# A change to a kernel

A Trainium2 kernel in raw Bass. Each change is traced through the code before it is run; then its result is given, and at the end why.

## The inputs

From the reference program:

~~~python
kernel_name = 'mk_seq_preln_d1_jaxref_r4_c6da50'
_drawn_inputs = setup_inputs
def setup_inputs(seed: int=0):
    np.random.seed(seed)
    _w = jnp.asarray
    def _L0_attn_setup():
        import jax, jax.numpy as jnp
        import numpy as np
        B, T, D = (4, 1024, 256)
        HD = 64
        H = D // HD
        C = 64
        key = jax.random.key(seed)
        k1, k2, k3 = jax.random.split(key, 3)
        out = jax.random.normal(k1, (B, T, D), jnp.float32)
        W_write = jax.random.normal(k2, (D, D), jnp.float32) * 0.03
        W_read = jax.random.normal(k3, (D, D), jnp.float32) * 0.03
        decay = jnp.full((H,), 4.6, jnp.float32)
        log_alpha = jnp.log(jnp.full((H,), 0.03, jnp.float32))
        return {'out': out, 'W_write': W_write, 'W_read': W_read, 'decay': decay, 'log_alpha': log_alpha}
    _L0_attn_in = _L0_attn_setup()
    def _L0_ffn_setup():
        import jax, jax.numpy as jnp
        import numpy as np
        NUM_EXPERTS = 8
        TOP_K = 2
        key = jax.random.key(seed)
        ks = jax.random.split(key, 6)
        B, S, D, F = (2, 512, 256, 1024)
        E = NUM_EXPERTS
        sd = 1.0 / np.sqrt(D)
        sf = 1.0 / np.sqrt(F)
        return {'x': jax.random.normal(ks[0], (B, S, D), dtype=jnp.float32), 'gate_w': jax.random.normal(ks[1], (E, D), dtype=jnp.float32) * sd, 'w1': jax.random.uniform(ks[2], (F, E, D), dtype=jnp.float32, minval=-sd, maxval=sd), 'b1': jax.random.uniform(ks[3], (E, F), dtype=jnp.float32, minval=-sd, maxval=sd), 'w2': jax.random.uniform(ks[4], (D, E, F), dtype=jnp.float32, minval=-sf, maxval=sf), 'b2': jax.random.uniform(ks[5], (E, D), dtype=jnp.float32, minval=-sf, maxval=sf)}
    _L0_ffn_in = _L0_ffn_setup()
    _d = {'L0_attn_out': _L0_attn_in['out'], 'L0_attn_W_write': _L0_attn_in['W_write'], 'L0_attn_W_read': _L0_attn_in['W_read'], 'L0_attn_decay': _L0_attn_in['decay'], 'L0_attn_log_alpha': _L0_attn_in['log_alpha'], 'L0_ffn_gate_w': _L0_ffn_in['gate_w'], 'L0_ffn_w1': _L0_ffn_in['w1'], 'L0_ffn_b1': _L0_ffn_in['b1'], 'L0_ffn_w2': _L0_ffn_in['w2'], 'L0_ffn_b2': _L0_ffn_in['b2']}
    _x0 = _d['L0_attn_out']
    _d['L0_attn_out'] = jax.random.normal(jax.random.fold_in(jax.random.key(seed), 1), (2, 2048, 256), dtype=_x0.dtype)
    del _x0
    return _d
def setup_inputs(seed=0):
    import zlib
    import numpy as np
    out = dict(_drawn_inputs(seed))
    spreads = {'L0_attn_decay': (4.599999904632568, 0.2), 'L0_attn_log_alpha': (-3.5065579414367676, 0.2)}
    factors = {'L0_ffn_b1': 8.0, 'L0_ffn_b2': 8.0}
    for name, (base, spread) in spreads.items():
        noise = np.random.default_rng([zlib.crc32(name.encode()), seed]).standard_normal(out[name].shape)
        drawn = base * np.exp(spread * noise) if base else spread * noise
        out[name] = jnp.asarray(drawn.astype(out[name].dtype))
    for name, factor in factors.items():
        out[name] = (out[name] * factor).astype(out[name].dtype)
    return out
~~~

## The kernel

This version passes the check below. Parts that the changes do not touch are left out, as marked.

~~~python
from contextlib import ExitStack
import numpy as np
import concourse.bass as bass
from concourse import mybir
F32 = mybir.dt.float32
F16 = mybir.dt.float16
BF16 = mybir.dt.bfloat16
I32 = mybir.dt.int32
U32 = mybir.dt.uint32
ALU = mybir.AluOpType
ACT = mybir.ActivationFunctionType
AX = mybir.AxisListType
P = 128
B, T, D = 2, 2048, 256
H, HD = 4, 64
E, F = 8, 1024
KD = D // P
MF = F // P
NCH = T // P
TOK = B * T
EPS = 1e-5
TILE = 256
SQ = 32
NQ = P // SQ
CAP = TILE + TOK
HALF = TILE // 2
NW = -(-(2 * TOK - E * (TILE - 1)) // TILE)
NN = (2 * TOK - NW * TILE + E * (HALF - 1)) // HALF
NT = NW + NN
ROW = D + E + 1
# ... lines 31 to 36 left out
LAG = 5
ROWS = 4
# ... lines 39 to 59 stand in the diff
def constants():
    c = np.zeros((P, NCONST), np.float32)
    p = np.arange(P)[:, None]
    f = np.arange(P)[None, :]
    def put(name, value):
        a, w = CONST[name]
        c[:, a:a + w] = value
# ... lines 67 to 75 left out
    put("padtoken", TOK + 2 * p + np.arange(2)[None, :])
    put("padrow", (E - 1) * CAP + 2 * p + np.arange(2)[None, :])
    put("place", P * np.arange(2)[None, :] + p)
# ... lines 79 to 85 stand in the diff
        def sb(name, shape, dt=F32):
            return ctx.enter_context(nc.sbuf_tensor(name, shape, dt))
        def sem(name):
            return ctx.enter_context(nc.semaphore(name))
# ... lines 90 to 94 left out
        def const_of(name, rows=P):
            a, w = CONST[name]
            return consts[0:rows, a:a + w]
        ident = const_of("ident")
        before = const_of("before")
        before16 = sb("before16", [P, P], BF16)
        ones16 = sb("ones16", [P, P], BF16)
# ... lines 102 to 114 left out
        warm = sb("warm", [P, 1])
        zcol = sb("zcol", [P, B * KD, 1])
        base = sb("base", [P, E])
# ... lines 118 to 124 stand in the diff
        zrow = compare[:, 0:2 * D]
        tab_i = sb("tab_i", [P, 2 * NT], I32)
        tile_row_i = tab_i[:, 0:NT]
        tile_exp_i = tab_i[:, NT:2 * NT]
# ... lines 129 to 135 left out
        at = [0]
# ... lines 137 to 154 left out
        row = row_words.rearrange("p (s b w) -> p s b w", s=ROWS, b=2)
        ww_words = row_words[:, 0:KD * D]
        end_one = at[0]
        at[0] = 0
# ... lines 159 to 162 left out
        h_hi = carve(4 * TILE).bitcast(F16).rearrange("p (s w) -> p s w", s=4)
# ... lines 164 to 174 left out
        by_batch = lambda v: v.rearrange("p (b e) -> p b e", b=B)
# ... lines 176 to 182 left out
        logit = by_batch(small(B * E))
        top = by_batch(small(B * 8))
        top_at = by_batch(small(B * 8, U32))
        shifted = by_batch(small(B * E))
        masked = by_batch(small(B * E))
        esum, rsum = small(B), small(B)
        slot_i = small(ROWS * B * 2, I32).rearrange("p (s w) -> p s w", s=ROWS)
        slots = by_batch(small(B * E))
        assert small_at[0] <= 188
# ... lines 192 to 197 stand in the diff
        ps_mT = psum[:, 1, :].rearrange("p (b k t) -> p b k t", b=2, k=KD)
        ps_rank = psum[:, 7, 0:B * E].rearrange("p (b e) -> p b e", b=B)
        ps_total = psum[:, 7, B * E:B * E + E]
# ... lines 201 to 208 left out
        const_in = sem("const_in")
        decay_in = sem("decay_in")
        proj_in = sem("proj_in")
        read_in = sem("read_in")
        gate_in = sem("gate_in")
        setup_act = sem("setup_act")
        setup_dve = sem("setup_dve")
# ... lines 216 to 218 left out
        row_out = [sem(f"row_out{s}") for s in range(ROWS)]
        x1_out = [sem(f"x1_out{s}") for s in range(2)]
        zrow_out = sem("zrow_out")
        S = {n: sem(n) for n in (
# ... lines 223 to 229 left out
        early_done = sem("early_done")
        wide_done = sem("wide_done")
        half_done = sem("half_done")
        table_step = sem("table_step")
        pad_out = sem("pad_out")
        padrow_done = sem("padrow_done")
        pad_sent = sem("pad_sent")
# ... lines 237 to 243 stand in the diff
        def active(n, lag):
            return 0 <= n - lag < NCH
        def reached(eng, name, n):
            if n >= 0:
                eng.wait_ge(S[name], n + 1)
# ... lines 249 to 251 left out
        def scattered(eng, m):
            if m >= 0:
                eng.wait_ge(row_out[m % ROWS], 64 * (m // ROWS + 1))
# ... lines 255 to 271 left out
        def came(eng, name, i):
            if i >= 0:
                eng.wait_ge(S2[name], i + 1)
# ... lines 275 to 286 left out
        def _(sp):
# ... lines 288 to 302 left out
            def step(n):
# ... lines 304 to 368 left out
        def _(pool):
# ... lines 370 to 377 left out
            def step(n):
                par = n % 2
                for lag, moments, ve, rs, shift, got, mid, end, last, used, ago in (
# ... lines 381 to 384 left out
                    if active(n, lag):
# ... lines 386 to 393 left out
                        pool.tensor_tensor(shift, shift, rs, ALU.mult).then_inc(S[last], 1)
                if active(n, 5):
# ... lines 396 to 398 left out
                    for b in range(B):
                        for k in range(2):
                            at_bk = slot_i[:, m % ROWS, 2 * b + k:2 * b + k + 1]
                            pool.indirect_dma_start(
                                out=sent, out_offset=bass.IndirectOffsetOnAxis(ap=at_bk, axis=0),
                                in_=row[:, m % ROWS, b, :], in_offset=None).then_inc(row_out[m % ROWS], 16)
                if n == 2:
# ... lines 406 to 408 left out
                    for c in range(2):
                        pool.indirect_dma_start(
# ... lines 411 to 418 stand in the diff
                    pool.wait_ge(x1_out[1], 16 * 5)
                if i == NE:
                    stored(pool)
                in_tile(pool, i)
                if i > 0:
                    pool.wait_ge(added, 16 * UNIT[i])
                for u in units(i):
                    came(pool, "ybias_done", u)
                    at_u = tile_in[:, u % 8, E:E + 1].bitcast(I32)
# ... lines 428 to 434 stand in the diff
        def _(a):
            for src, dst in ((decay, gam), (log_alpha, alphas)):
                a.dma_start(dst[:, 0:H], src.rearrange("(a h) -> a h", a=1).to_broadcast([P, H])).then_inc(decay_in, 16)
            a.wait_ge(decay_in, 32)
            a.activation(gam[:], gam[:], ACT.Exp, scale=-1.0).then_inc(setup_act, 1)
# ... lines 440 to 443 left out
            a.activation(decayK[:], lng[:, 0:H], ACT.Exp, scale=const_of("left")).then_inc(setup_act, 1)
# ... lines 445 to 448 left out
            a.activation(decayC[:], lng[:, H:H + KD], ACT.Exp, scale=float(P)).then_inc(setup_act, 1)
# ... lines 450 to 454 left out
            def split_high(j):
                a.wait_ge(w_in[j % 4], 16 * (j // 4 + 1))
                reached(a, "wlo_done", j - AHEAD)
                a.activation(halves[:, j * 2 * PIECE:j * 2 * PIECE + PIECE], weights[:, (j + AHEAD) * PIECE:(j + AHEAD + 1) * PIECE],
                             ACT.Copy, scale=WSCALE).then_inc(S["whi_done"], 1)
            def normed_transposed(m):
                reached(a, "mT_ps", m)
                reached(a, "logit_ps", m - 1)
                a.activation(xmT.rearrange("p b k t -> p (b k t)"), ps_mT.rearrange("p b k t -> p (b k t)"),
                             ACT.Copy).then_inc(S["mT_done"], 1)
            def high_tile(i):
# ... lines 466 to 468 left out
                a.activation(turned[:, i % 2, 0, :, 0:n].rearrange("p k (g t) -> p k g t", t=SQ),
                             tileT[:, 0:KD * n].rearrange("p (g k t) -> p k g t", k=KD, t=SQ),
                             ACT.Copy).then_inc(S2["thi_done"], 1)
# ... lines 472 to 477 stand in the diff
                    a.wait_ge(setup_dve, 14)
                scattered(a, m - ROWS)
# ... lines 480 to 542 left out
            def step(n):
                if 1 < n <= NCH + 1:
                    last_column(n - 1)
                if active(n, 1):
                    chunk_high(n - 1)
                for j in splits(n)[0:1]:
                    split_high(j)
                if active(n, 1):
                    chunk_residual(n - 1)
                if active(n, 5):
                    exponential(n - 5)
                if 1 <= n < NCH:
                    chunk_keys(n - 1)
                for j in splits(n)[1:2] if len(splits(n)) > 2 else ():
                    split_high(j)
                if active(n, 2):
                    chunk_values(n - 2)
                if active(n, 4):
                    normed_transposed(n - 4)
                for j in splits(n)[2:] if len(splits(n)) > 2 else splits(n)[1:]:
                    split_high(j)
                if active(n, 0):
                    chunk_normalise(n)
                if n == NCH + 1:
# ... lines 567 to 572 stand in the diff
            chunk_high(1)
            a.wait_ge(setup_act, 6)
# ... lines 575 to 583 left out
            def gelu(g):
                i = GROUP_TILE[g]
                came(a, "h_ps", g)
                if g == GROUP[i]:
                    came(a, "prep_done", i)
                if g == 0:
                    reached(a, "read_ps", NCH - 1)
                    reached(a, "state_ps", NCH - 2)
                came(a, "split_done", g - 2)
                n = rows_of(i)
                per = 2 * TILE // n
                for m in range(per):
                    mm = per * (g - GROUP[i]) + m
                    last = a.activation(act[:, g % 2, m * n:(m + 1) * n], ps_h[:, g % 2, m * n:(m + 1) * n],
                                        ACT.Gelu_apprx_tanh, scale=1.0 / WSCALE, bias=b1_cur[:, i % 2, mm:mm + 1])
                last.then_inc(S2["act_done"], 1)
            def gated_bias(i):
                came(a, "prep_done", i)
                a.wait_ge(b2_in[i % 2], 16 * (i // 2 + 1))
                added_unit(a, UNIT[i + 1] - 5)
# ... lines 604 to 624 stand in the diff
                if g - 3 == GROUP[i + 1] - 2:
                    gated_bias(i)
        @block.vector
        def _(v):
            v.memset(ones16[:], 1.0).then_inc(setup_dve, 1)
            def split_low(j):
                reached(v, "whi_done", j)
                v.scalar_tensor_tensor(out=halves[:, j * 2 * PIECE + PIECE:(j + 1) * 2 * PIECE],
                                       in0=weights[:, (j + AHEAD) * PIECE:(j + AHEAD + 1) * PIECE], scalar=WSCALE,
                                       in1=halves[:, j * 2 * PIECE:j * 2 * PIECE + PIECE], op0=ALU.mult,
                                       op1=ALU.subtract).then_inc(S["wlo_done"], 1)
# ... lines 636 to 641 left out
            def largest(m):
                reached(v, "logit_done", m)
                for b in range(B):
# ... lines 645 to 651 stand in the diff
                last.then_inc(S["top_at_done"], 1)
            def choose(m):
                reached(v, "top_at_done", m)
                v.tensor_tensor(pick[:], const_of("experts").unsqueeze(1).unsqueeze(1).to_broadcast([P, B, 2, E]),
                                top_at[:, :, 0:2].unsqueeze(3).to_broadcast([P, B, 2, E]),
# ... lines 657 to 668 stand in the diff
                v.tensor_tensor(slots, ps_rank, base[:].unsqueeze(1).to_broadcast([P, B, E]),
                                ALU.add).then_inc(S["slots_done"], 1)
                reached(v, "esum_done", m)
                v.reciprocal(rsum, esum).then_inc(S["rsum_done"], 1)
                reached(v, "slots_done", m)
                v.tensor_tensor(base[:], ps_total, base[:], ALU.add).then_inc(S["base_done"], 1)
                v.tensor_tensor(picked[:], pick[:], slots.unsqueeze(2).to_broadcast([P, B, 2, E]),
                                ALU.mult).then_inc(S["picked_done"], 1)
                reached(v, "rsum_done", m)
                reached(v, "masked_done", m)
                scattered(v, m - ROWS)
                v.tensor_tensor(row[:, m % ROWS, :, D:D + E], masked, rsum.unsqueeze(2).to_broadcast([P, B, E]),
                                ALU.mult).then_inc(S["gates_done"], 1)
                v.tensor_copy(row[:, m % ROWS, :, ROW - 1].bitcast(I32),
                              token_i[:, 2 * m:2 * m + 2]).then_inc(S["token_done"], 1)
                reached(v, "picked_done", m)
                with nc.allow_low_precision(reason="whole numbers below 2**24"):
                    v.tensor_reduce(slot_i[:, m % ROWS], picked[:].rearrange("p b k e -> p (b k) e"), AX.X,
                                    ALU.add).then_inc(S["slot_i_done"], 1)
# ... lines 688 to 703 left out
            def logits(m):
                reached(v, "logit_ps", m)
                reached(v, "top_at_done", m - 1)
                v.tensor_copy(logit, ps_logit).then_inc(S["logit_done"], 1)
# ... lines 708 to 752 left out
            def step(n):
# ... lines 754 to 798 left out
            def link(ins):
                count[0] += 1
                ins.then_inc(table_step, 1)
# ... lines 802 to 813 stand in the diff
                link(v.tensor_reduce(ends, c4, AX.X, ALU.add))
            def early_count():
                reached(v, "base_done", NCH - LAG - 1)
# ... lines 817 to 823 stand in the diff
                c5 = cmp[:, 0:NE * E].rearrange("p (t e) -> p t e", t=NE)
                spread = ends.unsqueeze(1).to_broadcast([P, NE, E])
                link(v.tensor_tensor(c5, tileno.unsqueeze(2).to_broadcast([P, NE, E]), spread, ALU.is_ge))
                v.tensor_reduce(t_exp[:, t], c5, AX.X, ALU.add)
                v.tensor_tensor(spare, ends, tiles, ALU.subtract)
                c6 = cmp2[:, 0:NE * E].rearrange("p (t e) -> p t e", t=NE)
# ... lines 830 to 836 left out
                link(v.scalar_tensor_tensor(out=t_start[:, t], in0=t_off[:, t], scalar=float(TILE), in1=t_base[:, t],
                                            op0=ALU.mult, op1=ALU.add))
                v.scalar_tensor_tensor(out=firsts, in0=firsts, scalar=float(TILE), in1=const_of("region"),
                                       op0=ALU.mult, op1=ALU.add)
# ... lines 841 to 907 stand in the diff
                came(v, "act_done", GROUP[max(i - 1, 0)] - 1)
                v.tensor_copy(b1_cur[:, i % 2], b1T[:].rearrange("p e m -> p (e m)")[:, bass.ds(e * MF, MF)])
                in_tile(v, i)
                came(v, "yout_done", UNIT[i + 1] - 9)
                for u in units(i):
                    own = tile_in[:, u % 8, bass.ds(e, 1)]
# ... lines 914 to 920 stand in the diff
                came(v, "gate_done", i)
# ... lines 922 to 924 left out
                last.then_inc(S2["prep_done"], 1)
            def turn(i):
                v.wait_ge(rows_ld[i % 2], 16 * NQ * (i // 2 + 1))
                came(v, "tlo_done", i - 1)
                w = slice(0, KD * rows_of(i))
                v.transpose(tileT[:, w], tile_rows[:, i % 2, w]).then_inc(S2["turned_done"], 1)
            def low_tile(i):
                came(v, "thi_done", i)
                n = rows_of(i)
                view = lambda part: turned[:, i % 2, part, :, 0:n].rearrange("p k (g t) -> p k g t", t=SQ)
# ... lines 935 to 944 stand in the diff
                came(v, "yout_done", UNIT[i + 1] - 1)
                came(v, "l2_done", GROUP[i + 1] - 1)
                for u in units(i):
                    v.scalar_tensor_tensor(out=yout[:, u % 4], in0=ps_y[u % 4][:, 1],
                                           scalar=gate_scaled[:, u % 8:u % 8 + 1], in1=yout[:, u % 4], op0=ALU.mult,
                                           op1=ALU.add).then_inc(S2["ylow_done"], 1)
                for u in units(i):
                    came(v, "ylow_done", u)
                    v.scalar_tensor_tensor(out=yout[:, u % 4], in0=ps_y[u % 4][:, 0],
                                           scalar=gate_scaled[:, u % 8:u % 8 + 1], in1=yout[:, u % 4], op0=ALU.mult,
                                           op1=ALU.add).then_inc(S2["ybias_done"], 1)
            def forget():
                v.wait_ge(setup_act, 1)
                v.tensor_scalar(gam[:], gam[:], 1.0, None, ALU.add).then_inc(setup_dve, 1)
                v.wait_ge(setup_dve, 2)
                v.reciprocal(gam[:], gam[:]).then_inc(setup_dve, 1)
            def spread_heads():
                for got, table in ((1, alphas), (2, lng)):
                    v.wait_ge(setup_act, got)
                    for side in range(2):
                        rows = slice(side * HD, (side + 1) * HD)
# ... lines 966 to 1027 left out
            chunk_queries(1)
            for j in splits(2):
# ... lines 1030 to 1084 stand in the diff
            def keep_warm(times):
                for _ in range(times):
# ... lines 1087 to 1115 left out
            def rank(m):
                reached(pe, "mask_done", m)
                if m == 0:
                    pe.wait_ge(setup_dve, 18)
# ... lines 1120 to 1129 stand in the diff
                if m != 1:
                    reached(pe, "queries_done", m - 1)
# ... lines 1132 to 1159 left out
            def reads(m):
# ... lines 1161 to 1168 left out
                for b in range(B):
                    for k in range(KD):
                        for side in range(2):
                            h = 2 * k + side
                            pe.matmul(ps_read[side * HD:(side + 1) * HD, b, k], vals[:, b, h * HD:(h + 1) * HD],
                                      scores[:, b, side, k], start=(b == 0 and k == 0), stop=True,
                                      skip_group_check=True)
# ... lines 1176 to 1193 left out
            def step(n):
                if active(n, 1):
                    turn_chunk(n - 1)
                if active(n, 3):
                    project(n - 3)
                if active(n, 4):
                    turn_normed(n - 4)
                if active(n, 2):
                    values(n - 2)
                if active(n, 2):
                    weigh(n - 2)
                if active(n, 5):
                    rank(n - 5)
                if 2 <= n <= NCH:
                    states(n - 2)
                if active(n, 4):
                    score_experts(n - 4)
                if active(n, 2):
                    reads(n - 2)
# ... lines 1213 to 1225 left out
            def w2_of(e, m):
                both_halves = halves[:, bass.ds(e * EW + (2 * (2 + m // 4) * PIECE + m % 4 * D), 2 * PIECE)]
# ... lines 1228 to 1234 stand in the diff
                for n, e in enumerate(got):
                    e_of[i + n] = e
            def pair(f, z):
# ... lines 1238 to 1252 left out
                for r in range(4):
                    if f is not None:
# ... lines 1255 to 1260 left out
                        if r == 3:
                            last.then_inc(S2["h_ps"], 1)
                    if z is not None:
# ... lines 1264 to 1270 left out
                        at = slice(mm * cols + c * P, mm * cols + (c + 1) * P)
                        pe.matmul(to, h_hi[:, z % 4, at], w2_of(e_of[t], m), start=(m == 0), stop=(m == MF - 1),
                                  skip_group_check=True)
                        last = pe.matmul(to[:, 0], h_lo[:, z % 4, at], w2_of(e_of[t], m)[:, 0], start=False,
                                         stop=(m == MF - 1), skip_group_check=True)
# ... lines 1276 to 1297 stand in the diff
                pair(g if g < NG else None, g - 3)
def kernel(L0_attn_out, L0_attn_W_write, L0_attn_W_read, L0_attn_decay, L0_attn_log_alpha,
# ... lines 1300 to 1326 left out
~~~

## The check

Each version is built for the chip and then run in the instruction-level simulator with its race detector on. The run must end, and the outputs must be finite and agree with the reference within bounds. A version can fail by a data race, a semaphore race, a deadlock, NaN or inf, wrong values, a read of memory that it has not written, or a refusal by the build. The simulator fills memory that was never written with NaN and refuses most reads of bytes that still belong to an earlier tile. The race detector takes semaphore waits and drains, with what follows from them, as order. Queue order serves between TensorE's matmuls and transposes, except in the row-tile case below; on another engine it does not order a compute instruction's write after an earlier compute instruction's read, whatever the distance. It also counts as data races, when nothing orders them, two engines on one PSUM bank and 32-partition quadrant, reads included; two matmuls from different row tiles of one tiling mode into one bank and quadrant; and two Pool instructions in which different Q7 cores both read or both write the same 16 partitions, the cores being counted from each operand's start partition. A wait on an engine's compute instruction covers its earlier compute instructions. Most reads of SBUF or PSUM bytes last written under another tensor's name are refused, padding included.

## Change 1, to the kernel above

~~~diff
--- before.py
+++ after.py
@@ -39,21 +39,36 @@
 PACED = 5
 PIECES = (0, 0, 1, 3, 3, 3, 3, 3, 2, 2, 2, 2, 2, 2, 2, 2)
 assert sum(PIECES) == NPIECE
-NE = 4
+NE = 6
 NF = NW - NE
-WIDE = [i < NE or i == NT - 1 or (i % 2 == 0 and i != NT - 2) for i in range(NT)]
-assert NF == NN and sum(WIDE) == NW
+NX = max(NF, NN)
+LATE = NCH - 2
+HELPED = range(4, 20)
+WIDE = [i <= NE or i == NT - 1 or (i > NE + 2 and i % 2 == 1 and i < NT - 3) for i in range(NT)]
+assert sum(WIDE) == NW and sum(WIDE[:NE + 2]) == NE + 1
+LATE_WIDE = [i for i in range(NE, NT) if WIDE[i]]
+NARROW = [i for i in range(NE, NT) if not WIDE[i]]
 GROUP = [sum(4 if w else 2 for w in WIDE[:i]) for i in range(NT + 1)]
 UNIT = [sum(2 if w else 1 for w in WIDE[:i]) for i in range(NT + 1)]
 NG = GROUP[NT]
 GROUP_TILE = [i for i in range(NT) for _ in range(GROUP[i], GROUP[i + 1])]
 STARTS = {GROUP[i]: i for i in range(2, NT)}
 UNIT_TILE = [i for i in range(NT) for _ in range(UNIT[i], UNIT[i + 1])]
+def runs(places):
+    found, n = [], 0
+    while n < len(places):
+        stride = places[n + 1] - places[n] if n + 1 < len(places) else 1
+        k = n + 1
+        while k < len(places) and places[k] - places[k - 1] == stride:
+            k += 1
+        found.append((slice(places[n], places[k - 1] + 1, stride), slice(n, k)))
+        n = k
+    return found
 CONST = {}
 _at = 0
 for _name, _width in (("ident", P), ("before", P), ("gap", P), ("index", P), ("left", 1), ("experts", E),
                       ("region", E), ("token", 2 * NCH), ("padtoken", 2), ("padrow", 2), ("place", 2), ("step", TOK // TILE),
-                      ("half", TOK // HALF), ("upto", E * E), ("tile", NF)):
+                      ("half", TOK // HALF), ("upto", E * E), ("tile", NX)):
     CONST[_name] = (_at, _width)
     _at += _width
 NCONST = _at
@@ -79,7 +94,7 @@
     put("step", np.arange(TOK // TILE)[None, :] * TILE)
     put("upto", (np.arange(E)[None, :] <= np.arange(E)[:, None]).reshape(1, -1))
     put("half", np.arange(TOK // HALF)[None, :] * HALF)
-    put("tile", np.arange(NF)[None, :])
+    put("tile", np.arange(NX)[None, :])
     return c
 def build(nc, x, w_write, w_read, decay, log_alpha, gate_w, experts, b1, b2, const, out):
     with ExitStack() as ctx:
@@ -118,7 +133,7 @@
         token_i = sb("token_i", [P, 2 * NCH], I32)
         pad = sb("pad", [P, 2, ROW])
         padrow_i = sb("padrow_i", [P, 2], I32)
-        tab = sb("tab", [P, 4 * E + 9 * NF])
+        tab = sb("tab", [P, 4 * E + 9 * NX])
         spread_words = E * TOK // HALF
         compare = sb("compare", [P, 3 * spread_words])
         cmp, cmp2, cmp3 = (compare[:, n * spread_words:(n + 1) * spread_words] for n in range(3))
@@ -192,6 +207,13 @@
         pick = sb("pick", [P, B, 2, E])
         picked = sb("picked", [P, B, 2, E])
         mask = sb("mask", [P, B, E], BF16)
+        late_mask = sb("late_mask", [P, 2, B, E], BF16)
+        late_shifted = sb("late_shifted", [P, 2 * B * E])
+        late_masked = sb("late_masked", [P, 2, B, E])
+        late_esum = sb("late_esum", [P, 2 * B])
+        late_rsum = sb("late_rsum", [P, 2 * B])
+        mask_of = lambda m: mask[:] if m < LATE else late_mask[:, m - LATE]
+        shifted_of = lambda m: shifted if m < LATE else by_batch(late_shifted[:, (m - LATE) * B * E:(m - LATE + 1) * B * E])
         psum = ctx.enter_context(nc.psum_tensor("psum", [P, 8, 512], F32))
         ps_xT = psum[:, 0, :].rearrange("p (b k t) -> p b k t", b=2, k=KD)
         ps_xT_of = lambda m: ps_xT if m != 1 else ps_mT
@@ -237,7 +259,7 @@
         b2_in = [sem(f"b2_in{s}") for s in range(2)]
         tile_ld = [sem(f"tile_ld{s}") for s in range(4)]
         rows_ld = [sem(f"rows_ld{s}") for s in range(2)]
-        S2 = {n: sem(n) for n in ("gate_done", "turned_done", "thi_done", "tlo_done", "prep_done", "h_ps", "act_done", "hhi_done", "split_done", "l2_done", "ylow_done", "ybias_done",
+        S2 = {n: sem(n) for n in ("gate_done", "turned_done", "thi_done", "tlo_done", "prep_done", "h_ps", "act_done", "hhi_done", "hhi_act_done", "split_done", "l2_done", "ylow_done", "ybias_done",
                                   "yout_done")}
         added = sem("added")
         block = ctx.enter_context(nc.Block())
@@ -411,8 +433,6 @@
                             out=sent, out_offset=bass.IndirectOffsetOnAxis(ap=padrow_i[:, c:c + 1], axis=0),
                             in_=pad[:, c, :], in_offset=None).then_inc(pad_sent, 16)
             stage_one(step, 0)
-            for n in range(NCH + 2, NCH + LAG):
-                step(n)
             def add(i):
                 if i == 0:
                     pool.wait_ge(x1_out[0], 16 * 6)
@@ -428,7 +448,11 @@
                     pool.indirect_dma_start(
                         out=out, out_offset=bass.IndirectOffsetOnAxis(ap=at_u, axis=0),
                         in_=yout[:, u % 4], in_offset=None, compute_op=ALU.add).then_inc(added, 16)
-            for i in range(NT):
+            step(NCH + 2)
+            step(NCH + 3)
+            add(0)
+            step(NCH + 4)
+            for i in range(1, NT):
                 add(i)
             pool.wait_ge(added, 16 * UNIT[NT])
         @block.scalar
@@ -472,6 +496,11 @@
             def exponential(m):
                 reached(a, "shifted_done", m)
                 a.activation(shifted, shifted, ACT.Exp).then_inc(S["exp_done"], 1)
+            def late_exponential():
+                reached(a, "shifted_done", NCH - 1)
+                a.activation(late_shifted[:], late_shifted[:], ACT.Exp).then_inc(S["exp_done"], 2)
+            def ready_gelu():
+                a.activation(warm[:], zcol[:, 0], ACT.Gelu_apprx_tanh)
             def normalise(m):
                 reached(a, "shift2_done", m)
                 if m < 2:
@@ -567,6 +596,8 @@
                     high_tile(0)
                 if active(n, 3):
                     normalise(n - 3)
+                if n == NCH + 1:
+                    exponential(NCH - 3)
                 if active(n, 2):
                     reads_high(n - 2)
             chunk_high(0)
@@ -604,21 +635,29 @@
                 for u in units(i):
                     a.activation(yout[:, u % 4], b2_cur[:, i % 2], ACT.Copy,
                                  scale=gate_cur[:, u % 8:u % 8 + 1]).then_inc(S2["yout_done"], 1)
-            exponential(NCH - 3)
+            def high_half(g):
+                came(a, "act_done", g)
+                came(a, "l2_done", g - 4)
+                a.activation(h_hi[:, g % 4], act[:, g % 2], ACT.Copy).then_inc(S2["hhi_act_done"], 1)
+            ready_gelu()
             gelu(0)
+            gelu(1)
             normed_transposed(NCH - 2)
-            gelu(1)
             high_tile(1)
             gelu(2)
             normalise(NCH - 1)
-            exponential(NCH - 2)
             gelu(3)
+            gelu(4)
             normed_transposed(NCH - 1)
-            gelu(4)
-            exponential(NCH - 1)
+            high_half(4)
             for g in range(5, NG + 3):
                 if g < NG:
                     gelu(g)
+                if g in HELPED:
+                    high_half(g)
+                if g == 6:
+                    late_exponential()
+                    ready_gelu()
                 if g + 3 in STARTS:
                     high_tile(STARTS[g + 3])
                 i = GROUP_TILE[g - 3]
@@ -645,7 +684,7 @@
                     last = v.max(top[:, b], logit[:, b])
                 last.then_inc(S["top_done"], 1)
                 reached(v, "top_done", m)
-                v.tensor_tensor(shifted, logit, top[:, :, 0:1].to_broadcast([P, B, E]),
+                v.tensor_tensor(shifted_of(m), logit, top[:, :, 0:1].to_broadcast([P, B, E]),
                                 ALU.subtract).then_inc(S["shifted_done"], 1)
                 for b in range(B):
                     last = v.max_index(top_at[:, b], top[:, b], logit[:, b])
@@ -657,12 +696,45 @@
                                 ALU.is_equal).then_inc(S["pick_done"], 1)
                 reached(v, "pick_done", m)
                 reached(v, "rank_ps", m - 1)
-                v.tensor_tensor(mask[:], pick[:, :, 0], pick[:, :, 1], ALU.add).then_inc(S["mask_done"], 1)
+                v.tensor_tensor(mask_of(m), pick[:, :, 0], pick[:, :, 1], ALU.add).then_inc(S["mask_done"], 1)
             def weigh_gates(m):
                 reached(v, "exp_done", m)
                 v.tensor_reduce(esum, shifted, AX.X, ALU.add).then_inc(S["esum_done"], 1)
                 reached(v, "mask_done", m)
                 v.tensor_tensor(masked, shifted, mask[:], ALU.mult).then_inc(S["masked_done"], 1)
+            def late_place(m):
+                reached(v, "rank_ps", m)
+                reached(v, "base_done", m - 1)
+                v.tensor_tensor(slots, ps_rank, base[:].unsqueeze(1).to_broadcast([P, B, E]),
+                                ALU.add).then_inc(S["slots_done"], 1)
+                scattered(v, m - ROWS)
+                v.tensor_copy(row[:, m % ROWS, :, ROW - 1].bitcast(I32),
+                              token_i[:, 2 * m:2 * m + 2]).then_inc(S["token_done"], 1)
+                reached(v, "slots_done", m)
+                v.tensor_tensor(base[:], ps_total, base[:], ALU.add).then_inc(S["base_done"], 1)
+                v.tensor_tensor(picked[:], pick[:], slots.unsqueeze(2).to_broadcast([P, B, 2, E]),
+                                ALU.mult).then_inc(S["picked_done"], 1)
+                reached(v, "picked_done", m)
+                with nc.allow_low_precision(reason="whole numbers below 2**24"):
+                    v.tensor_reduce(slot_i[:, m % ROWS], picked[:].rearrange("p b k e -> p (b k) e"), AX.X,
+                                    ALU.add).then_inc(S["slot_i_done"], 1)
+            def late_gates():
+                reached(v, "exp_done", NCH - 1)
+                reached(v, "mask_done", NCH - 1)
+                by_chunk = late_shifted[:].rearrange("p (c b e) -> p c b e", c=2, b=B)
+                v.tensor_reduce(late_esum[:], late_shifted[:].rearrange("p (c e) -> p c e", e=E), AX.X,
+                                ALU.add).then_inc(S["esum_done"], 2)
+                v.tensor_tensor(late_masked[:], by_chunk, late_mask[:], ALU.mult).then_inc(S["masked_done"], 2)
+                reached(v, "esum_done", NCH - 1)
+                v.reciprocal(late_rsum[:], late_esum[:]).then_inc(S["rsum_done"], 2)
+                reached(v, "rsum_done", NCH - 1)
+                reached(v, "masked_done", NCH - 1)
+                for m in (LATE, NCH - 1):
+                    scattered(v, m - ROWS)
+                    c = m - LATE
+                    v.tensor_tensor(row[:, m % ROWS, :, D:D + E], late_masked[:, c],
+                                    late_rsum[:, c * B:(c + 1) * B].unsqueeze(2).to_broadcast([P, B, E]),
+                                    ALU.mult).then_inc(S["gates_done"], 1)
             def place(m):
                 reached(v, "rank_ps", m)
                 reached(v, "base_done", m - 1)
@@ -802,12 +874,13 @@
                 v.wait_ge(table_step, count[0])
             tiles, ends, firsts, spare = (tab[:, i * E:(i + 1) * E] for i in range(4))
             t_shift, t_exp, t_begin, t_off, t_end, t_first, t_own, t_base, t_start = (
-                tab[:, 4 * E + i * NF:4 * E + (i + 1) * NF] for i in range(9))
-            def count_tiles(rows, steps, n):
+                tab[:, 4 * E + i * NX:4 * E + (i + 1) * NX] for i in range(9))
+            def count_full(rows, steps, n):
                 c3 = cmp[:, 0:E * n].rearrange("p (e j) -> p e j", e=E)
                 link(v.tensor_tensor(c3, rows.unsqueeze(2).to_broadcast([P, E, n]),
                                      const_of(steps).unsqueeze(1).to_broadcast([P, E, n]), ALU.is_gt))
                 link(v.tensor_reduce(tiles, c3, AX.X, ALU.add))
+            def count_up():
                 c4 = cmp[:, 0:E * E].rearrange("p (e j) -> p e j", e=E)
                 link(v.tensor_tensor(c4, tiles.unsqueeze(1).to_broadcast([P, E, E]),
                                      const_of("upto").rearrange("p (e j) -> p e j", e=E), ALU.mult))
@@ -817,7 +890,8 @@
                 v.wait_ge(zrow_out, 16)
                 link(v.scalar_tensor_tensor(out=spare, in0=base[:], scalar=float(1 - TILE), in1=const_of("region"),
                                             op0=ALU.add, op1=ALU.subtract))
-                count_tiles(spare, "step", TOK // TILE)
+                count_full(spare, "step", TOK // TILE)
+                count_up()
             def early_table():
                 t = slice(0, NE)
                 tileno = const_of("tile")[:, t]
@@ -841,67 +915,73 @@
                 v.tensor_copy(tile_exp_i[:, t], t_exp[:, t])
                 link(v.tensor_copy(tile_row_i[:, t], t_start[:, t]))
                 v.sem_inc(early_done, 1)
-            spread = lambda x: x.unsqueeze(1).to_broadcast([P, NF, E])
-            c5, c6, c7 = (c[:, 0:NF * E].rearrange("p (t e) -> p t e", e=E) for c in (cmp, cmp2, cmp3))
-            def count_wide():
+            w = slice(0, NF)
+            spread_w = lambda x: x.unsqueeze(1).to_broadcast([P, NF, E])
+            w5, w6, w7 = (c[:, 0:NF * E].rearrange("p (t e) -> p t e", e=E) for c in (cmp, cmp2, cmp3))
+            spread = lambda x: x.unsqueeze(1).to_broadcast([P, NN, E])
+            c5, c6, c7 = (c[:, 0:NN * E].rearrange("p (t e) -> p t e", e=E) for c in (cmp, cmp2, cmp3))
+            def rows_left():
                 reached(v, "base_done", NCH - 1)
                 link(v.tensor_tensor(spare, base[:], firsts, ALU.subtract))
                 link(v.tensor_scalar(spare, spare, float(1 - TILE), None, ALU.add))
-                count_tiles(spare, "step", TOK // TILE)
-            def table_wide():
-                tileno = const_of("tile")
-                link(v.tensor_tensor(c5, tileno.unsqueeze(2).to_broadcast([P, NF, E]), spread(ends), ALU.is_ge))
-                v.tensor_reduce(t_exp, c5, AX.X, ALU.add)
-                v.tensor_tensor(spare, ends, tiles, ALU.subtract)
-                v.scalar_tensor_tensor(out=c7, in0=c5, scalar=float(E * CAP), in1=spread(firsts), op0=ALU.mult,
+            def wide_owner():
+                tileno = const_of("tile")[:, w]
+                link(v.tensor_tensor(w5, tileno.unsqueeze(2).to_broadcast([P, NF, E]), spread_w(ends), ALU.is_ge))
+                v.tensor_reduce(t_exp[:, w], w5, AX.X, ALU.add)
+                link(v.tensor_tensor(spare, ends, tiles, ALU.subtract))
+            def wide_first():
+                v.scalar_tensor_tensor(out=w7, in0=w5, scalar=float(E * CAP), in1=spread_w(firsts), op0=ALU.mult,
                                        op1=ALU.add)
-                link(v.tensor_tensor(c6, c5, spread(ends), ALU.mult))
-                v.tensor_reduce(t_first, c7, AX.X, ALU.min)
+                link(v.tensor_tensor(w6, w5, spread_w(ends), ALU.mult))
+                link(v.tensor_reduce(t_first[:, w], w7, AX.X, ALU.min))
+            def wide_begin():
                 v.tensor_scalar(spare, spare, float(NF), None, ALU.min)
-                v.tensor_copy(tile_exp_i[:, NE:NT - 2:2], t_exp[:, 0:NF - 1])
-                v.tensor_copy(tile_exp_i[:, NT - 1:NT], t_exp[:, NF - 1:NF])
-                link(v.tensor_reduce(t_begin, c6, AX.X, ALU.max))
-                link(v.tensor_tensor(t_off, tileno, t_begin, ALU.subtract))
+                for at, n in runs(LATE_WIDE):
+                    v.tensor_copy(tile_exp_i[:, at], t_exp[:, n])
+                link(v.tensor_reduce(t_begin[:, w], w6, AX.X, ALU.max))
+            def wide_start():
+                link(v.tensor_tensor(t_off[:, w], const_of("tile")[:, w], t_begin[:, w], ALU.subtract))
                 v.tensor_scalar(tiles, ends, float(NF), None, ALU.min)
-                link(v.scalar_tensor_tensor(out=t_start, in0=t_off, scalar=float(TILE), in1=t_first, op0=ALU.mult,
-                                            op1=ALU.add))
+                link(v.scalar_tensor_tensor(out=t_start[:, w], in0=t_off[:, w], scalar=float(TILE), in1=t_first[:, w],
+                                            op0=ALU.mult, op1=ALU.add))
                 v.tensor_tensor(tiles, tiles, spare, ALU.subtract)
-                v.tensor_copy(tile_row_i[:, NE:NT - 2:2], t_start[:, 0:NF - 1])
-                link(v.tensor_copy(tile_row_i[:, NT - 1:NT], t_start[:, NF - 1:NF]))
+                for at, n in runs(LATE_WIDE):
+                    last = v.tensor_copy(tile_row_i[:, at], t_start[:, n])
+                link(last)
                 v.sem_inc(wide_done, 1)
-            def count_half():
+            def rows_over():
                 link(v.scalar_tensor_tensor(out=firsts, in0=tiles, scalar=float(TILE), in1=firsts, op0=ALU.mult,
                                             op1=ALU.add))
                 link(v.tensor_tensor(spare, base[:], firsts, ALU.subtract))
-                count_tiles(spare, "half", TOK // HALF)
-            def table_half():
-                tileno = const_of("tile")
-                link(v.tensor_tensor(c5, tileno.unsqueeze(2).to_broadcast([P, NF, E]), spread(ends), ALU.is_ge))
+            def half_owner():
+                link(v.tensor_tensor(c5, const_of("tile").unsqueeze(2).to_broadcast([P, NN, E]), spread(ends), ALU.is_ge))
                 v.tensor_reduce(t_exp, c5, AX.X, ALU.add)
-                v.scalar_tensor_tensor(out=c6, in0=c5, scalar=float(E * CAP), in1=spread(base[:]), op0=ALU.mult,
-                                       op1=ALU.add)
+                link(v.scalar_tensor_tensor(out=c6, in0=c5, scalar=float(E * CAP), in1=spread(base[:]), op0=ALU.mult,
+                                            op1=ALU.add))
+            def half_bounds():
                 link(v.scalar_tensor_tensor(out=c7, in0=c5, scalar=float(E * CAP), in1=spread(firsts), op0=ALU.mult,
                                             op1=ALU.add))
                 v.tensor_reduce(t_end, c6, AX.X, ALU.min)
-                v.tensor_reduce(t_first, c7, AX.X, ALU.min)
+                link(v.tensor_reduce(t_first, c7, AX.X, ALU.min))
+            def half_begin():
                 link(v.tensor_tensor(c5, c5, spread(ends), ALU.mult))
                 link(v.tensor_reduce(t_begin, c5, AX.X, ALU.max))
-            def place_half():
-                tileno = const_of("tile")
                 v.tensor_scalar(t_own, t_exp, float(E), None, ALU.is_lt)
+            def half_start():
                 v.tensor_scalar(t_base, t_first, float(HALF), None, ALU.add)
-                link(v.tensor_tensor(t_off, tileno, t_begin, ALU.subtract))
+                link(v.tensor_tensor(t_off, const_of("tile"), t_begin, ALU.subtract))
                 link(v.scalar_tensor_tensor(out=t_base, in0=t_off, scalar=float(HALF), in1=t_base, op0=ALU.mult,
                                             op1=ALU.add))
                 link(v.tensor_tensor(t_start, t_base, t_end, ALU.min))
+                link(v.tensor_scalar(t_exp, t_exp, float(E - 1), None, ALU.min))
+            def half_place():
                 v.tensor_tensor(t_shift, t_base, t_start, ALU.subtract)
                 link(v.scalar_tensor_tensor(out=t_start, in0=t_start, scalar=float(-HALF), in1=t_own, op0=ALU.add,
                                             op1=ALU.mult))
-                v.tensor_copy(tile_row_i[:, NE + 1:NT - 2:2], t_start[:, 0:NF - 1])
-                v.tensor_copy(tile_row_i[:, NT - 2:NT - 1], t_start[:, NF - 1:NF])
-                link(v.tensor_scalar(t_exp, t_exp, float(E - 1), None, ALU.min))
-                v.tensor_copy(tile_exp_i[:, NE + 1:NT - 2:2], t_exp[:, 0:NF - 1])
-                link(v.tensor_copy(tile_exp_i[:, NT - 2:NT - 1], t_exp[:, NF - 1:NF]))
+                for at, n in runs(NARROW):
+                    v.tensor_copy(tile_row_i[:, at], t_start[:, n])
+                    last = v.tensor_copy(tile_exp_i[:, at], t_exp[:, n])
+                link(last)
                 v.sem_inc(half_done, 1)
             def prepare(i):
                 e = v.value_load(tile_exp_i[0:1, i:i + 1], min_val=0, max_val=E - 1)
@@ -914,7 +994,7 @@
                     if WIDE[i]:
                         last = v.tensor_copy(gate_cur[:, u % 8:u % 8 + 1], own)
                     else:
-                        n = (i - NE) // 2
+                        n = NARROW.index(i)
                         last = v.scalar_tensor_tensor(out=gate_cur[:, u % 8:u % 8 + 1], in0=const_of("place")[:, 0:1],
                                                       scalar=t_shift[:, n:n + 1], in1=own, op0=ALU.is_ge, op1=ALU.mult)
                 last.then_inc(S2["gate_done"], 1)
@@ -935,10 +1015,13 @@
                 v.tensor_tensor(view(1), tileT[:, 0:KD * n].rearrange("p (g k t) -> p k g t", k=KD, t=SQ), view(0),
                                 ALU.subtract).then_inc(S2["tlo_done"], 1)
             def split(g):
-                came(v, "act_done", g)
-                came(v, "l2_done", g - 4)
-                v.tensor_copy(h_hi[:, g % 4], act[:, g % 2]).then_inc(S2["hhi_done"], 1)
-                came(v, "hhi_done", g)
+                if g not in HELPED:
+                    came(v, "act_done", g)
+                    came(v, "l2_done", g - 4)
+                    v.tensor_copy(h_hi[:, g % 4], act[:, g % 2]).then_inc(S2["hhi_done"], 1)
+                    v.wait_ge(S2["hhi_done"], sum(n not in HELPED for n in range(g + 1)))
+                else:
+                    v.wait_ge(S2["hhi_act_done"], g + 1 - HELPED[0])
                 v.tensor_tensor(h_lo[:, g % 4], act[:, g % 2], h_hi[:, g % 4],
                                 ALU.subtract).then_inc(S2["split_done"], 1)
             def finish(i):
@@ -1030,55 +1113,75 @@
                 split_low(j)
             stage_one(step, 3)
             m = NCH - 3
-            turn(1)
             largest(m)
             choose(m)
             prepare(0)
             weigh_gates(m)
+            turn(1)
+            split(0)
+            split(1)
+            low_tile(1)
             residual(NCH - 1)
             residual_stats(NCH - 1)
             residual_moments(NCH - 1)
-            split(0)
             place(m)
-            low_tile(1)
             logits(m + 1)
             largest(m + 1)
             choose(m + 1)
-            split(1)
-            weigh_gates(m + 1)
+            split(2)
             prepare(1)
-            split(2)
-            place(m + 1)
             split(3)
-            logits(m + 2)
-            largest(m + 2)
-            choose(m + 2)
+            late_place(m + 1)
+            turn(2)
             split(4)
-            turn(2)
-            weigh_gates(m + 2)
-            place(m + 2)
             for g in range(5, NG + 3):
                 i = GROUP_TILE[g - 3]
                 if g - 3 == GROUP[i + 1] - 1:
                     finish(i)
                 if g < NG:
                     split(g)
+                if g == 5:
+                    logits(m + 2)
+                    largest(m + 2)
+                    choose(m + 2)
+                if g == 6:
+                    late_place(m + 2)
                 if g + 4 in STARTS:
                     turn(STARTS[g + 4])
                 if g + 3 in STARTS:
                     low_tile(STARTS[g + 3])
                 if g + 2 in STARTS:
                     prepare(STARTS[g + 2])
-                if g == 5:
-                    count_wide()
                 if g == 6:
-                    table_wide()
+                    late_gates()
+                if g == 7:
+                    rows_left()
+                    count_full(spare, "step", TOK // TILE)
                 if g == 8:
-                    count_half()
+                    count_up()
                 if g == 9:
-                    table_half()
+                    wide_owner()
                 if g == 10:
-                    place_half()
+                    wide_first()
+                if g == 11:
+                    wide_begin()
+                if g == 12:
+                    wide_start()
+                if g == 13:
+                    rows_over()
+                if g == 14:
+                    count_full(spare, "half", TOK // HALF)
+                if g == 15:
+                    count_up()
+                    half_owner()
+                if g == 16:
+                    half_bounds()
+                if g == 17:
+                    half_begin()
+                if g == 18:
+                    half_start()
+                if g == 19:
+                    half_place()
         @block.tensor
         def _(pe):
             three = [(k, x, w) for k in range(KD) for x, w in HIGH_LOW]
@@ -1120,10 +1223,10 @@
                 reached(pe, "x1_done", min(m + 2, NCH - 1))
                 if m > NCH - LAG:
                     reached(pe, "base_done", m - 1)
-                pe.matmul(ps_rank, before16[:], mask[:], start=True, stop=True)
-                pe.matmul(ps_rank[:, 1], ones16[:], mask[:, 0], start=False, stop=True, skip_group_check=True)
-                pe.matmul(ps_total, ones16[:], mask[:, 0], start=True, stop=False)
-                pe.matmul(ps_total, ones16[:], mask[:, 1], start=False, stop=True).then_inc(S["rank_ps"], 1)
+                pe.matmul(ps_rank, before16[:], mask_of(m), start=True, stop=True)
+                pe.matmul(ps_rank[:, 1], ones16[:], mask_of(m)[:, 0], start=False, stop=True, skip_group_check=True)
+                pe.matmul(ps_total, ones16[:], mask_of(m)[:, 0], start=True, stop=False)
+                pe.matmul(ps_total, ones16[:], mask_of(m)[:, 1], start=False, stop=True).then_inc(S["rank_ps"], 1)
             def turn_chunk(m):
                 s = m % 2
                 reached(pe, "xn_done", m)
@@ -1228,7 +1331,7 @@
                 return both_halves.rearrange("p (l c) -> p l c", l=2)[:, :, 0:D]
             e_of = {}
             def load_experts(i):
-                k = min(NE, NT - i)
+                k = NE if i == 0 else min(4, NT - i)
                 _, got = nc.values_load_multi_w_load_instructions(
                     tile_exp_i[0:1, i:i + k], engines=(mybir.EngineType.PE,), min_val=0, max_val=E - 1,
                     skip_runtime_bounds_check_because="the table holds a minimum with the last expert")
@@ -1276,22 +1379,23 @@
                         if r == 3:
                             last.then_inc(S2["l2_done"], 1)
             pair(0, None)
+            pair(1, None)
             turn_normed(NCH - 2)
             project(NCH - 1)
-            pair(1, None)
+            pair(2, None)
             rank(NCH - 3)
             score_experts(NCH - 2)
-            pair(2, None)
             pair(3, 0)
             rank(NCH - 2)
+            pair(4, 1)
             turn_normed(NCH - 1)
-            pair(4, 1)
+            pair(5, 2)
             score_experts(NCH - 1)
-            pair(5, 2)
+            pair(6, 3)
             rank(NCH - 1)
-            for g in range(6, NG + 3):
+            for g in range(7, NG + 3):
                 i = GROUP_TILE[min(g, NG - 1)]
-                if g < NG and (i + 1) % NE == 0 and i + 1 < NT and g == GROUP[i + 1] - 1:
+                if g < NG and (i + 1 - NE) % 4 == 0 and NE <= i + 1 < NT and g == GROUP[i + 1] - 1:
                     if i + 1 == NE:
                         pe.wait_ge(half_done, 1)
                     load_experts(i + 1)
~~~

### Trace

1. The hunks, in order.
- Tables: `NE` 4 to 6, `NF` 19, `NX`, `LATE` 14, `HELPED` 4..19, new `WIDE`, `runs`.
- `CONST["tile"]` and `tab` are sized by `NX`.
- New SBUF tensors are `late_mask`, `late_shifted`, `late_masked`, `late_esum`, `late_rsum`; new semaphore `hhi_act_done`.
- Pool: `add(0)` goes between `step(NCH+3)` and `step(NCH+4)`.
- ACT: `late_exponential`, `ready_gelu`, `high_half`; `exponential(NCH-3)` moves into `step(NCH+1)`, ahead of `reads_high`.
- Vector: `late_place`, `late_gates`, table code cut into pieces, new tail order, `split` halved.
- TensorE: `mask_of`, first expert load of six, new tail order.

2. Table sizes. NW = ceil(6152/256) = 25, NN = 2808//128 = 21, NT = 46, NF = 19, NX = 21. Wide tiles are 0..6, 9, 11, ..., 41 and 45: 7+17+1 = 25, so the assert holds, and `WIDE[:8]` sums to 7. LATE_WIDE has 19 entries and NARROW has 21. NG = 100+42 = 142.
`runs(LATE_WIDE)` gives slice(6,10,3) with n 0:2, slice(11,42,2) with n 2:18, and 45 with n 18:19. `runs(NARROW)` gives 7,8; then 10..42 by 2 (17 places); then 43,44. Counts match. 21*8 = 168 words fit in 256.

3. Does the early table have six full tiles? After chunk 10 there are 5632 assignments, and the full tiles number at least (5632-8*255)/256, hence 15. Over the whole run at least 25 are full, so 19 remain. Closed.

4. Table pieces. `link` ends with `v.wait_ge(table_step, count[0])`, which covers earlier Vector work. `w7` is read after `link(w6)`; `t_first` is linked; `tiles` is formed before the link of `t_start`; `c5` is rewritten in `half_begin` only after `link(v.tensor_reduce(t_first, ...))`. `t_own` reads `t_exp` before the clamp, with links between. The pair `t_shift` then `t_start` in `half_place` has a write of `t_start` after an unlinked read; that pair stood in the same order in the version that passed. The changed pieces add no new pair of this kind.

5. Expert loads. Tiles 0..5 load first, then at i+1 = 6, 10, ..., 42. The first waits `half_done` at g = 23, and `half_place` runs at g = 19 on Vector. The last covers 42..45. Closed.

6. `split` and `high_half`. For g = 4, ACT waits act_done 5 and l2_done 1, then raises hhi_act_done to 1; Vector waits g+1-4 = 1. At g = 19 the value is 16. At g = 20 Vector waits hhi_done for 4+1 = 5 non-helped groups. `gelu(g)` waits split_done(g-2), behind both reads of `act`. `h_hi` is rewritten after l2_done(g-4). Whether `pair` waits on `hhi_done` is in left-out lines.

7. Late routing. exp_done is 13 after chunks 0..12, 14 after chunk 13, and 16 after the late one. `late_gates` adds 2 to esum, masked and rsum, and 1 per chunk to gates. `late_place(15)` writes `picked` after `largest(15)` has waited on a later Vector instruction. `mask_of(15)` has its own slot. Closed.

8. Tail order across engines. Vector `choose(14)` waits rank_ps 14, from `rank(13)` after `pair(2)`, which needs gelu(0). `gelu(4)` needs `prepare(1)` and split_done(2), both issued before Vector's `split(4)`. `split(4)` needs `normed_transposed(15)`, hence `turn_normed(15)` after `pair(4,1)`, and that needs splits 0..1. Group 5: `score_experts(15)` follows `pair(5,2)`, then `choose(15)`, then ACT's `late_exponential` at g = 6. Pool's `step(19)` needs gates_done 15 from `late_gates`, which of Pool's scatters waits only for those of chunks 10 and 11. No cycle in this part.

9. The moved exponential. ACT at n = 17 runs `normalise(14)`, then `exponential(13)`, whose first line is `reached(a, "shifted_done", m)`, so shifted_done >= 14, and only then `reads_high(15)`. Who gives the fourteenth increment? Only `largest(m)` raises it, and Vector calls `largest(13)` in the tail, after `stage_one(step, 3)`; a second call in `step` would spoil the count. So ACT stands before `reads_high(15)` until Vector has left its whole stage-one loop.

10. Does Vector's last step need `reads_high(15)`? The body is left out. What is printed narrows it: the tail, shown in full, goes to `residual(NCH - 1)` with no low-half call for the reads, and TensorE issues `project(NCH - 1)` in the tail. Pairs `split_high`/`split_low` and `high_tile`/`low_tile` show the pattern: ACT copies the high part, Vector subtracts it. TensorE uses `HIGH_LOW` operands. The read result is in PSUM (`ps_read`), and the Trainium skill (PSUM) says GpSimd cannot touch PSUM, so Pool cannot form the low part from it. If the low part exists, it is in Vector's stage-one steps and waits for ACT's high part.

11. The cycle then reads: Vector in step 17 waits for `reads_high(15)`; ACT waits for shifted_done 14; `largest(13)` is behind Vector's step 17. Before the change ACT ran `reads_high(15)` first and `exponential(13)` after the stage, so the cycle was absent. ScalarE and VectorE queues are strict FIFO by the Trainium skill (PSUM), so neither can pass its stuck wait. The exact wait line remains unseen.

12. Other places. `pair(1)` now precedes `project(15)`, and splits 0 and 1 precede `residual(15)`; the banks of `ps_h` and the carve overlap of `h_hi` are left out, so a hazard there is neither shown nor closed. `ready_gelu` writes only `warm`. The late buffers add 352 bytes per partition, small growth.

13. Weighing. Tables, counts and late routing close. The riskiest edit is `exponential(NCH - 3)` ahead of `reads_high(15)`: it makes ACT depend on Vector's tail while Vector's stage most likely depends on ACT's remaining work. That would stop on every schedule, ahead of the possible overlaps of step 12. The forecast is a deadlock, with doubt because one wait is in left-out lines.

Verdict before the run: it deadlocks (chance of passing: 36 in 100).

### Result

The version passed the check.

## Why change 1 passed

A near version failed with a semaphore race:

~~~text
SemaphoreRace: Activation (I-4495) increments semaphore 195:hhi_done from 4 to 5 and is not ordered after DVE (I-6824)'s wait for it >= 4, which can be met by DVE (I-6822) (incremented it to 4) and also by this update: on hardware the wait may pass after either.
~~~

From that version to this one:

~~~diff
--- before.py
+++ after.py
@@ -260,5 +260,5 @@
         tile_ld = [sem(f"tile_ld{s}") for s in range(4)]
         rows_ld = [sem(f"rows_ld{s}") for s in range(2)]
-        S2 = {n: sem(n) for n in ("gate_done", "turned_done", "thi_done", "tlo_done", "prep_done", "h_ps", "act_done", "hhi_done", "split_done", "l2_done", "ylow_done", "ybias_done",
+        S2 = {n: sem(n) for n in ("gate_done", "turned_done", "thi_done", "tlo_done", "prep_done", "h_ps", "act_done", "hhi_done", "hhi_act_done", "split_done", "l2_done", "ylow_done", "ybias_done",
                                   "yout_done")}
         added = sem("added")
@@ -639,5 +639,5 @@
                 came(a, "act_done", g)
                 came(a, "l2_done", g - 4)
-                a.activation(h_hi[:, g % 4], act[:, g % 2], ACT.Copy).then_inc(S2["hhi_done"], 1)
+                a.activation(h_hi[:, g % 4], act[:, g % 2], ACT.Copy).then_inc(S2["hhi_act_done"], 1)
             ready_gelu()
             gelu(0)
@@ -1020,5 +1020,7 @@
                     came(v, "l2_done", g - 4)
                     v.tensor_copy(h_hi[:, g % 4], act[:, g % 2]).then_inc(S2["hhi_done"], 1)
-                came(v, "hhi_done", g)
+                    v.wait_ge(S2["hhi_done"], sum(n not in HELPED for n in range(g + 1)))
+                else:
+                    v.wait_ge(S2["hhi_act_done"], g + 1 - HELPED[0])
                 v.tensor_tensor(h_lo[:, g % 4], act[:, g % 2], h_hi[:, g % 4],
                                 ALU.subtract).then_inc(S2["split_done"], 1)
~~~

The easiest place to break was the split of high-half copies between two engines. Vector copies groups outside `HELPED`; ACT copies 4..19.

In the near version both raised `hhi_done`. Vector's wait for 4 belongs to group 3, and ACT's `high_half(4)` could raise the count from 4 to 5 with nothing ordering it after that wait or after the increments that the wait counted. The message names this: the wait for >= 4 "can be met by DVE (I-6822)" and also by Activation (I-4495). The deciding rule comes from the message: an increment that can satisfy a wait which did not count it must be ordered after that wait or after the increments that the wait counted.

Here ACT raises only `hhi_act_done` and Vector only `hhi_done`. The waits are recounted: `sum(n not in HELPED for n in range(g + 1))` gives 4 at g = 3 and 5 at g = 20. `g + 1 - HELPED[0]` gives 1 at g = 4 and 16 at g = 19. Each wait therefore has one incrementing engine and names its own copy.

The buffers stay safe: `high_half` waits `l2_done` for g - 4 before rewriting `h_hi`, and `gelu` waits `split_done` for g - 2 before rewriting `act`.

On a chip. No chip run of this version is shown, and a pass in the simulator leaves that open.

The trace in hindsight. Step 10 went wrong. "If the low part exists, it is in Vector's stage-one steps and waits for ACT's high part" was inferred from function names. No printed line makes Vector's stage wait for `reads_high(NCH - 1)`. Steps 11 and 13 then used it as an edge of a cycle, and step 13 said it "would stop on every schedule". The pass shows that no wait in Vector's stage needs it: with step 9's edge, such a wait would have closed the cycle. Step 9's printed half stands: ACT waits for `largest(NCH - 3)` in Vector's tail. One printed edge is not a cycle.

Step 6 counted the two semaphores rightly but did not ask why there are two. The printed `then_inc` and wait lines show one incrementing engine for each, and that was the risk worth naming. Step 4 closed the `t_shift` read before the `t_start` write on the earlier version's pass, not on a line; no fault was reported there.

To carry over. When part of a job moves to a second engine, give each incrementing engine its own semaphore, or order its increments after the waits they could meet or after the increments that those waits count, and recount each wait over that engine's share. Call a deadlock only when every wait of the cycle is printed.
